# Half-step local-attention transformer blocks around a global per-head attention

A Trainium2 kernel in Tile, and a series of changes to it. Each change is traced through the code, then its result is given.

The eight batches of `x` stay in SBUF while `ffn(False)`, `global_attention()` and `ffn(True)` update them in place. Each `ffn` runs two generators, `first` over even batches and `second` over odd ones, and the `live` loop interleaves their code one yield at a time with `first` ahead by `LAG` segments. A layer is windowed attention (`front`, `scores`, `values`, `turn`, `project`) followed by `glu`, with matmuls and transposes on TensorE into the PSUM tags `ps1` and `ps2`, evacuation on ScalarE and VectorE, and elementwise work on those two and GpSimd. Some tags carry the stream index `k`, while `u`, `o`, `pT`, `t2` and the PSUM tags are shared by both streams. Semaphores are generated from tile accesses, and a tile holds one of its tag's slots from its first write until its last reader is done.

## The inputs

The reference program's inputs, by name, type and shape:

~~~text
L0_attn_x: float32 [8, 512, 256]
L0_attn_weight: float32 [4096, 256]
L0_ffn_wqkv: float32 [2, 256, 1536]
L0_ffn_q_scale: float32 [2, 64]
L0_ffn_k_scale: float32 [2, 64]
L0_ffn_wo: float32 [2, 512, 256]
L0_ffn_ln_g: float32 [2, 256]
L0_ffn_ln_b: float32 [2, 256]
L0_ffn_w1: float32 [2, 256, 1364]
L0_ffn_b1: float32 [2, 1364]
L0_ffn_w2: float32 [2, 682, 256]
L0_ffn_b2: float32 [2, 256]
~~~

## The kernel

This version passes the check below.

~~~python
from contextlib import ExitStack
import concourse.bass as bass
import concourse.tile as tile
from concourse import mybir
from concourse.masks import make_identity
from concourse._compat import with_exitstack
F32 = mybir.dt.float32
AF = mybir.ActivationFunctionType
ALU = mybir.AluOpType
AX = mybir.AxisListType
PSUM = bass.MemoryType.PSUM
P = 128
B, N, D = 8, 512, 256
NT = N // P
DEPTH, HEADS, DH, WINDOW = 2, 8, 64, 128
INNER = HEADS * DH
NPAIR = HEADS // 2
HID = int(D * 4 * 2 / 3)
NHC = -(-HID // P)
LAST = HID - (NHC - 1) * P
QK_SCALE = 8.0
AH, AHD = 16, 16
NEG = -1.0e30
LAG = 6
NVEC = 4 + 2 * NHC
@with_exitstack
def macaron(ctx: ExitStack, tc: tile.TileContext, x, weight, wqkv, wo, w1, w2, b2, vecs, qk_scales, rotary, out):
    nc = tc.nc
    const = ctx.enter_context(tc.tile_pool(name="const", bufs=1))
    xpool = ctx.enter_context(tc.tile_pool(name="xpool", bufs=1))
    wpool = ctx.enter_context(tc.tile_pool(name="wpool", bufs=1))
    small = ctx.enter_context(tc.tile_pool(name="small", bufs=4))
    ypool = ctx.enter_context(tc.tile_pool(name="ypool", bufs=2))
    zpool = ctx.enter_context(tc.tile_pool(name="zpool", bufs=2))
    ps1 = ctx.enter_context(tc.tile_pool(name="ps1", bufs=4, space=PSUM))
    ps2 = ctx.enter_context(tc.tile_pool(name="ps2", bufs=2, space=PSUM))
    xs = []
    for b in range(B):
        xs.append(xpool.tile([P, NT, D], F32, tag=f"x{b}", name=f"x{b}"))
    def load_x(b):
        nc.sync.dma_start(out=xs[b], in_=x[b].rearrange("(t p) c -> p t c", p=P))
    def load_weights(pool, l):
        wq = pool.tile([P, 2, 3 * INNER], F32, tag=f"wqkv{l}", name=f"wqkv{l}")
        for part in range(3):
            cols = slice(part * INNER, (part + 1) * INNER)
            nc.sync.dma_start(out=wq[:, :, cols], in_=wqkv[l, :, cols].rearrange("(k p) f -> p k f", p=P))
        o = pool.tile([P, NPAIR, D], F32, tag=f"wo{l}", name=f"wo{l}")
        nc.sync.dma_start(out=o, in_=wo[l].rearrange("(k p) f -> p k f", p=P))
        up = pool.tile([P, 2, 2 * HID], F32, tag=f"w1{l}", name=f"w1{l}")
        nc.sync.dma_start(out=up, in_=w1[l].rearrange("(k p) f -> p k f", p=P))
        down = pool.tile([P, NHC, D], F32, tag=f"w2{l}", name=f"w2{l}")
        nc.gpsimd.memset(down[:, NHC - 1, :], 0.0)
        full = (NHC - 1) * P
        nc.sync.dma_start(out=down[:, : NHC - 1, :], in_=w2[l, :full, :].rearrange("(k p) f -> p k f", p=P))
        nc.sync.dma_start(out=down[:LAST, NHC - 1, :], in_=w2[l, full:, :])
        nc.sync.dma_start(out=down[LAST : LAST + 1, NHC - 1, :], in_=b2[l : l + 1, :])
        return wq, o, up, down
    load_x(0)
    load_x(1)
    weights = [load_weights(wpool, 0), None]
    tabs, vec = [], []
    for l in range(DEPTH):
        tab = const.tile([P, NT, 2, 2, DH], F32, tag=f"tab{l}", name=f"tab{l}")
        nc.scalar.dma_start(out=tab.rearrange("p t a s d -> p (t a s d)"), in_=rotary)
        sc = zpool.tile([P, 2, 2, DH], F32, tag=f"z{l}", name="sc")
        nc.scalar.dma_start(out=sc.rearrange("p a s d -> p (a s d)"), in_=qk_scales[l : l + 1, :].partition_broadcast(P))
        ve = const.tile([P, NVEC], F32, tag=f"vec{l}", name=f"vec{l}")
        nc.scalar.dma_start(out=ve, in_=vecs[l])
        vec.append(ve)
        for t in range(NT):
            nc.gpsimd.tensor_mul(tab[:, t], tab[:, t], sc)
        tabs.append(tab)
    ident = const.tile([P, P], F32, tag="ident")
    make_identity(nc, ident)
    nhalf = const.tile([P, 2 * HEADS], F32, tag="nhalf")
    nc.gpsimd.memset(nhalf, -0.5)
    mask = const.tile([P, 2, P], F32, tag="mask")
    nc.gpsimd.memset(mask, 0.0)
    nc.gpsimd.affine_select(
        out=mask[:, 0, :], in_=mask[:, 0, :], compare_op=ALU.is_ge, fill=NEG, base=0, pattern=[[1, P]], channel_multiplier=-1
    )
    nc.gpsimd.affine_select(
        out=mask[:, 1, :], in_=mask[:, 1, :], compare_op=ALU.is_ge, fill=NEG, base=0, pattern=[[-1, P]], channel_multiplier=1
    )
    def layernorm_stats(halves):
        mv = small.tile([P, NT, 2], F32, tag="mv")
        for t, pieces in enumerate(halves):
            st = small.tile([P, len(pieces), 6], F32, tag="bnst")
            for i, piece in enumerate(pieces):
                nc.vector.bn_stats(st[:, i, :], piece)
            nc.vector.bn_aggr(mv[:, t, :], st.rearrange("p a b -> p (a b)"))
        ve = small.tile([P, NT], F32, tag="ve")
        nc.vector.tensor_scalar_add(ve, mv[:, :, 1], 1e-5)
        rstd = small.tile([P, NT], F32, tag="rstd")
        nc.gpsimd.tensor_tensor(rstd, ve, nhalf[:, :NT], ALU.pow)
        return mv, rstd
    def normalize(dst, src, mv, rstd, t):
        nc.vector.tensor_scalar(dst, src, mv[:, t, 0:1], rstd[:, t : t + 1], ALU.subtract, ALU.mult)
    def layernorm(src, k):
        mv, rstd = layernorm_stats([[src[:, t, :]] for t in range(NT)])
        y = ypool.tile([P, NT, D], F32, tag=f"y{k}", name="y")
        for t in range(NT):
            normalize(y[:, t, :], src[:, t, :], mv, rstd, t)
        return y
    def transposed(src, c):
        pt = ps1.tile([P, NT, P], F32, tag="ps1")
        for t in range(NT):
            nc.tensor.transpose(pt[:, t, :], src[:, t, c * P : (c + 1) * P], ident)
        return pt.rearrange("p t q -> p (t q)")
    def shifted(src, k):
        z = zpool.tile([P, N + 1], F32, tag=f"z{k}", name="z")
        nc.gpsimd.memset(z[:, 0:1], 0.0)
        nc.vector.tensor_copy(z[:, 1:], transposed(src, 1))
        return z
    def attention(work, k, y, l):
        wqkv_sb, wo_sb = weights[l][:2]
        z0 = zpool.tile([P, N + 1], F32, tag=f"z{k}", name="z0")
        nc.scalar.copy(z0[:, :N], transposed(y, 0))
        z1 = shifted(y, k)
        y1 = ypool.tile([P, NT, D], F32, tag=f"y{k}", name="y1")
        kT, v = {}, {}
        def front(t):
            tok = slice(t * P, (t + 1) * P)
            qk = ps2.tile([P, 2, INNER], F32, tag="ps2")
            vp = ps1.tile([P, INNER], F32, tag="ps1")
            for part, dst in ((0, qk[:, 0, :]), (1, qk[:, 1, :]), (2, vp)):
                for c, z in ((0, z0), (1, z1)):
                    nc.tensor.matmul(
                        dst, lhsT=z[:, tok], rhs=wqkv_sb[:, c, part * INNER : (part + 1) * INNER], start=(c == 0), stop=(c == 1)
                    )
            vt = work.tile([P, INNER], F32, tag=f"v{k}", name="vt", bufs=3)
            nc.scalar.copy(vt, vp)
            v[t] = vt
            t2 = work.tile([P, 2, HEADS, 2, DH // 2], F32, tag="t2", bufs=1)
            nc.scalar.activation(t2.rearrange("p s h a d -> p (s h a d)"), qk.rearrange("p s f -> p (s f)"), AF.Square)
            ss = small.tile([P, 2 * HEADS], F32, tag="ss")
            nc.vector.reduce_sum(ss, t2.rearrange("p s h a d -> p (s h) (a d)"), axis=AX.X)
            nc.vector.tensor_scalar_max(ss, ss, 1e-24)
            rn = small.tile([P, 2 * HEADS], F32, tag="rn")
            nc.gpsimd.tensor_tensor(rn, ss, nhalf, ALU.pow)
            qn = work.tile([P, 2, HEADS, 2, DH // 2], F32, tag=f"qn{k}", name="qn", bufs=1)
            nc.vector.tensor_mul(
                qn.rearrange("p s h a d -> p (s h) (a d)"),
                qk.rearrange("p s (h d) -> p (s h) d", d=DH),
                rn.unsqueeze(2).to_broadcast([P, 2 * HEADS, DH]),
            )
            half = DH // 2
            tb = tabs[l][:, t]
            for a in range(2):
                nc.gpsimd.tensor_mul(
                    t2[:, :, :, a, :],
                    qn[:, :, :, 1 - a, :],
                    tb[:, 1, :, a * half : (a + 1) * half].unsqueeze(2).to_broadcast([P, 2, HEADS, half]),
                )
            qf = qn.rearrange("p s h a d -> p s h (a d)")
            nc.vector.tensor_mul(qf, qf, tb[:, 0].unsqueeze(2).to_broadcast([P, 2, HEADS, DH]))
            nc.vector.tensor_add(qn, qn, t2)
            return qn
        def scores(t, qn):
            qT = work.tile([P, NPAIR, P], F32, tag=f"qT{k}", name="qT", bufs=1)
            kt = work.tile([P, NPAIR, P], F32, tag=f"kT{k}", name="kt", bufs=2)
            for s, dst in ((0, qT), (1, kt)):
                pt = ps1.tile([P, NPAIR, P], F32, tag="ps1")
                for pr in range(NPAIR):
                    nc.tensor.transpose(pt[:, pr, :], qn[:, s, 2 * pr : 2 * pr + 2].rearrange("p h a d -> p (h a d)"), ident)
                if s == 0:
                    nc.vector.tensor_copy(dst, pt)
                else:
                    nc.scalar.copy(dst, pt)
            kT[t] = kt
            blocks = [1] if t == 0 else [0, 1]
            lo, nk = blocks[0], len(blocks)
            probs = []
            rsum = small.tile([P, HEADS], F32, tag="rs")
            for g in range(2):
                sp = ps2.tile([P, 2, 2, 2, P], F32, tag="ps2")
                for i in range(2):
                    for j in blocks:
                        for par in range(2):
                            rows = slice(par * DH, (par + 1) * DH)
                            nc.tensor.matmul(
                                sp[:, par, i, j, :],
                                lhsT=qT[rows, 2 * g + i, :],
                                rhs=kT[t - 1 + j][rows, 2 * g + i, :],
                                start=True,
                                stop=True,
                            )
                pr_ = work.tile([P, 4, nk, P], F32, tag=f"p{k}", name="pr_", bufs=2)
                spv = sp.rearrange("p a i j k -> p (a i) j k")[:, :, lo:, :].rearrange("p h j k -> p h (j k)")
                prv = pr_.rearrange("p h j k -> p h (j k)")
                mk = mask[:, lo:, :].rearrange("p j k -> p (j k)").unsqueeze(1).to_broadcast([P, 4, nk * P])
                nc.vector.tensor_add(prv, spv, mk)
                nmax = small.tile([P, 4], F32, tag="nmax")
                nc.vector.tensor_reduce(nmax, prv, AX.X, ALU.max, negate=True)
                for h in range(4):
                    hd = 4 * g + 2 * (h % 2) + h // 2
                    nc.scalar.activation(
                        prv[:, h, :], prv[:, h, :], AF.Exp, bias=nmax[:, h : h + 1], accum_out=rsum[:, hd : hd + 1]
                    )
                probs.append(pr_)
            return probs, rsum
        def values(t, probs, rsum):
            nk = min(t, 1) + 1
            po = ps1.tile([P, HEADS, DH], F32, tag="ps1")
            parts = [(g, par) for g in range(2) for par in range(2)]
            turned = []
            for n in range(len(parts) + 2):
                if n < len(parts):
                    g, par = parts[n]
                    pt = ps1.tile([P, 2, nk, P], F32, tag="ps1")
                    for i in range(2):
                        for j in range(nk):
                            nc.tensor.transpose(pt[:, i, j, :], probs[g][:, 2 * par + i, j, :], ident)
                    pT = work.tile([P, 2, nk, P], F32, tag="pT", bufs=3)
                    nc.scalar.copy(pT, pt)
                    turned.append(pT)
                if n >= 2:
                    g, par = parts[n - 2]
                    for i in range(2):
                        hd = 2 * (2 * g + i) + par
                        for j in range(nk):
                            nc.tensor.matmul(
                                po[:, hd, :],
                                lhsT=turned[n - 2][:, i, j, :],
                                rhs=v[t - nk + 1 + j][:, hd * DH : (hd + 1) * DH],
                                start=(j == 0),
                                stop=(j == nk - 1),
                            )
            rinv = small.tile([P, HEADS], F32, tag="ri")
            nc.vector.reciprocal(rinv, rsum)
            o = work.tile([P, NPAIR, P], F32, tag="o", bufs=2)
            nc.vector.tensor_mul(
                o.rearrange("p a (h d) -> p (a h) d", d=DH), po, rinv.unsqueeze(2).to_broadcast([P, HEADS, DH])
            )
            return o
        def turn(o):
            pt = ps1.tile([P, NPAIR, P], F32, tag="ps1")
            for pr in range(NPAIR):
                nc.tensor.transpose(pt[:, pr, :], o[:, pr, :], ident)
            nc.scalar.copy(o, pt)
        def project(t, oT):
            py = ps1.tile([P, D], F32, tag="ps1")
            for pr in range(NPAIR):
                nc.tensor.matmul(py, lhsT=oT[:, pr, :], rhs=wo_sb[:, pr, :], start=(pr == 0), stop=(pr == NPAIR - 1))
            nc.vector.tensor_add(y1[:, t, :], py, y[:, t, :])
        qn = front(0)
        yield
        for t in range(NT):
            if t > 0:
                turn(o)
            probs, rsum = scores(t, qn)
            if t > 0:
                project(t - 1, o)
            yield
            if t + 1 < NT:
                qn = front(t + 1)
                yield
            o = values(t, probs, rsum)
            yield
        turn(o)
        yield
        project(NT - 1, o)
        return y1
    def glu(work, k, y1, l, xb, last):
        w1_sb, w2_sb = weights[l][2:]
        z = shifted(y1, k)
        sh = ps1.tile([P, NT, P], F32, tag="ps1")
        for t in range(NT):
            nc.tensor.transpose(sh[:, t, :], z[:, t * P : (t + 1) * P], ident)
        mv, rstd = layernorm_stats([[y1[:, t, :P], sh[:, t, :]] for t in range(NT)])
        hn = ypool.tile([P, NT, D], F32, tag=f"y{k}", name="hn")
        for t in range(NT):
            normalize(hn[:, t, :P], y1[:, t, :P], mv, rstd, t)
            normalize(hn[:, t, P:], sh[:, t, :], mv, rstd, t)
        yield
        hT = []
        for c in range(2):
            h = zpool.tile([P, N + 1], F32, tag=f"z{k}", name="h")
            nc.vector.tensor_scalar(
                h[:, :N], transposed(hn, c), vec[l][:, c : c + 1], vec[l][:, 2 + c : 3 + c], ALU.mult, ALU.add
            )
            hT.append(h)
        us = []
        for m in range(NHC):
            n = P if m < NHC - 1 else LAST
            if m % 2 == 0:
                u2 = work.tile([P, 2, N], F32, tag="u", bufs=3)
                us.append(u2)
            u = us[-1][:, m % 2, :]
            if n < P:
                nc.gpsimd.memset(u, 1.0)
            ag = ps2.tile([P, 2, N], F32, tag="ps2")
            for s in (1, 0):
                for c in range(2):
                    at = s * HID + m * P
                    nc.tensor.matmul(
                        ag[:n, s, :], lhsT=w1_sb[:, c, at : at + n], rhs=hT[c][:, :N], start=(c == 0), stop=(c == 1)
                    )
            bias = vec[l][:, 4:].rearrange("p (s m) -> p s m", s=2)
            nc.scalar.activation(u[:n], ag[:n, 1, :], AF.Gelu, bias=bias[:n, 1, m : m + 1])
            nc.vector.scalar_tensor_tensor(u[:n], ag[:n, 0, :], bias[:n, 0, m : m + 1], u[:n], ALU.add, ALU.mult)
            if m % 2 == 1:
                yield
        y2 = ypool.tile([P, NT, D], F32, tag=f"y{k}", name="y2")
        for t in range(NT):
            py = ps1.tile([P, D], F32, tag="ps1")
            for m in range(NHC):
                nc.tensor.matmul(
                    py,
                    lhsT=us[m // 2][:, m % 2, t * P : (t + 1) * P],
                    rhs=w2_sb[:, m, :],
                    start=(m == 0),
                    stop=(m == NHC - 1),
                )
            nc.vector.tensor_add(y2[:, t, :], py, y1[:, t, :])
            if last:
                nc.vector.scalar_tensor_tensor(xb[:, t, :], y2[:, t, :], 0.5, xb[:, t, :], ALU.mult, ALU.add)
            if t % 2 == 1:
                yield
        return y2
    def ffn(store):
        def stream(work, k, batches):
            for b in batches:
                y = layernorm(xs[b], k)
                yield
                for l in range(DEPTH):
                    y1 = yield from attention(work, k, y, l)
                    y = yield from glu(work, k, y1, l, xs[b], l == DEPTH - 1)
                if store:
                    nc.sync.dma_start(out=out[b].rearrange("(t p) c -> p t c", p=P), in_=xs[b])
        with tc.tile_pool(name="work", bufs=2) as work, tc.tile_pool(name="w_1", bufs=1) as w_1:
            weights[1] = load_weights(w_1, 1)
            if not store:
                for b in range(2, B):
                    load_x(b)
            first, second = stream(work, 0, range(0, B, 2)), stream(work, 1, range(1, B, 2))
            for _ in range(LAG):
                next(first)
            live = [second, first]
            while live:
                for s in list(live):
                    try:
                        next(s)
                    except StopIteration:
                        live.remove(s)
    def global_attention():
        with tc.tile_pool(name="gwork", bufs=2) as work, tc.tile_pool(name="gw", bufs=1) as gw:
            wa = []
            for hp in range(AH // 2):
                w = gw.tile([P, 2, 2, D], F32, tag=f"wa{hp}", name=f"wa{hp}")
                for c in range(2):
                    nc.sync.dma_start(
                        out=w[:, c],
                        in_=weight[hp * 2 * D : (hp + 1) * 2 * D, :].rearrange("(h c p) f -> c p h f", h=2, p=P)[c],
                    )
                wa.append(w)
            for b in range(B):
                k = b % 2
                y = layernorm(xs[b], k)
                zT = []
                for c in range(2):
                    z = zpool.tile([P, N + 1], F32, tag=f"z{k}", name="z")
                    nc.vector.tensor_copy(z[:, :N], transposed(y, c))
                    zT.append(z)
                hT = work.tile([P, AH // 4, N], F32, tag="hT", bufs=2)
                for t in range(NT):
                    pad = work.tile([P, AH, 32], F32, tag="pad", bufs=2)
                    nc.gpsimd.memset(pad, 0.0)
                    nc.gpsimd.tensor_copy(pad[:, :, :AHD], y[:, t, :].rearrange("p (h d) -> p h d", d=AHD))
                    pt = ps1.tile([P, AH // 4, P], F32, tag="ps1")
                    for g in range(AH // 4):
                        nc.tensor.transpose(pt[:, g, :], pad[:, 4 * g : 4 * g + 4, :].rearrange("p h d -> p (h d)"), ident)
                    nc.scalar.copy(hT[:, :, t * P : (t + 1) * P], pt)
                for hp in range(AH // 2):
                    es = []
                    rsum = small.tile([P, 2, NT], F32, tag="rsum")
                    for i in range(2):
                        e = work.tile([P, NT, N], F32, tag="e", bufs=4)
                        es.append(e)
                    for s in range(NT):
                        for i in range(2):
                            h = 2 * hp + i
                            rows = slice(32 * (h % 4), 32 * (h % 4) + AHD)
                            sp = ps1.tile([P, N], F32, tag="ps1")
                            nc.tensor.matmul(
                                sp, lhsT=hT[rows, h // 4, s * P : (s + 1) * P], rhs=hT[rows, h // 4, :], start=True, stop=True
                            )
                            nc.scalar.activation(
                                es[i][:, s, :], sp, AF.Exp, scale=1.0 / AHD**0.5, accum_out=rsum[:, i, s : s + 1]
                            )
                    rinv = small.tile([P, 2, NT], F32, tag="rinv")
                    nc.vector.reciprocal(rinv, rsum)
                    xw = work.tile([P, NT, 2, D], F32, tag="xw", bufs=2)
                    for s in range(NT):
                        pv = ps1.tile([P, 2 * D], F32, tag="ps1")
                        for c in range(2):
                            nc.tensor.matmul(
                                pv,
                                lhsT=zT[c][:, s * P : (s + 1) * P],
                                rhs=wa[hp][:, c].rearrange("p h f -> p (h f)"),
                                start=(c == 0),
                                stop=(c == 1),
                            )
                        nc.vector.tensor_copy(xw[:, s].rearrange("p h f -> p (h f)"), pv)
                    for i in range(2):
                        for t in range(NT):
                            pa = ps2.tile([P, D], F32, tag="ps2")
                            for s in range(NT):
                                nc.tensor.matmul(
                                    pa, lhsT=es[i][:, s, t * P : (t + 1) * P], rhs=xw[:, s, i, :], start=(s == 0), stop=(s == NT - 1)
                                )
                            nc.vector.scalar_tensor_tensor(
                                xs[b][:, t, :], pa, rinv[:, i, t : t + 1], xs[b][:, t, :], ALU.mult, ALU.add
                            )
    ffn(False)
    global_attention()
    ffn(True)
def _rotary():
    import numpy as np
    f32 = np.float32
    idx = np.arange(0, DH, 2, dtype=f32)
    inv_freq = (f32(1.0) / f32(10000.0) ** (idx / f32(DH))).astype(f32)
    t = np.arange(N, dtype=f32)
    freqs = (t[:, None] * inv_freq[None, :]).astype(f32)
    freqs = np.concatenate([freqs, freqs], axis=-1)
    base = ((idx + f32(0.4 * DH)) / f32(1.4 * DH)).astype(f32)
    power = ((t - f32(N // 2)) / f32(WINDOW // 2)).astype(f32)
    scale = (base[None, :] ** power[:, None]).astype(f32)
    scale = np.concatenate([scale, scale], axis=-1)
    cos, sin = np.cos(freqs), np.sin(freqs)
    sin = np.concatenate([-sin[:, : DH // 2], sin[:, DH // 2 :]], axis=-1)
    tab = np.stack([cos * scale * f32(QK_SCALE), cos / scale, sin * scale * f32(QK_SCALE), sin / scale], axis=1)
    return np.ascontiguousarray(tab.reshape(NT, P, 4 * DH).transpose(1, 0, 2).reshape(P, NT * 4 * DH).astype(f32))
def kernel(**inputs):
    import numpy as np
    import concourse.bacc as bacc
    from concourse.bass_utils import run_bass_kernel_spmd
    a = {k.replace("L0_ffn_", "").replace("L0_attn_", ""): np.ascontiguousarray(v) for k, v in inputs.items()}
    def by_partition(u):
        n = -(-u.shape[1] // P)
        u = np.pad(u, ((0, 0), (0, n * P - u.shape[1])))
        return u.reshape(DEPTH, n, P).transpose(0, 2, 1)
    vecs = np.concatenate([by_partition(u) for u in (a["ln_g"], a["ln_b"], a["b1"][:, :HID], a["b1"][:, HID:])], axis=2)
    qs, ks, half = a["q_scale"], a["k_scale"], DH // 2
    scales = np.concatenate([qs, ks, qs[:, half:], qs[:, :half], ks[:, half:], ks[:, :half]], axis=1)
    arrays = {
        "x": a["x"],
        "weight": a["weight"],
        "wqkv": a["wqkv"],
        "wo": a["wo"],
        "w1": a["w1"],
        "w2": a["w2"],
        "b2": a["b2"],
        "vecs": np.ascontiguousarray(vecs),
        "qk_scales": np.ascontiguousarray(scales),
        "rotary": _rotary(),
    }
    nc = bacc.Bacc("TRN2", target_bir_lowering=False, num_devices=1)
    feeds, args = {}, []
    for name, v in arrays.items():
        feeds[f"in_{name}_dram"] = v
        args.append(nc.dram_tensor(f"in_{name}_dram", v.shape, mybir.dt.from_np(v.dtype), kind="ExternalInput").ap())
    args.append(nc.dram_tensor("out_dram", a["x"].shape, F32, kind="ExternalOutput").ap())
    with tile.TileContext(nc) as tc:
        macaron(tc, *args)
    r = run_bass_kernel_spmd(nc, [feeds], core_ids=[0])
    return r.results[0]["out_dram"]
~~~

## The check

Each version is built for the chip and then run in the instruction-level simulator with its race detector on. The run must end, and the outputs must be finite and agree with the reference within bounds. A version can fail by a data race (a PSUM bank conflict among them), a semaphore race, a deadlock, NaN or inf, wrong values, a read of memory that it has not written, or a refusal by the build. The simulator fills memory that was never written with NaN and refuses most reads of bytes that still belong to an earlier tile. Tile gives a tile its slot at its first write; tiles of one tag take their slots in the order in which the code first writes them, while other ready work may be reordered; a deadlock over slots is found when the kernel is built.

## Change 1, to the kernel above

~~~diff
--- before.py
+++ after.py
@@ -21,7 +21,7 @@
 QK_SCALE = 8.0
 AH, AHD = 16, 16
 NEG = -1.0e30
-LAG = 6
+LAG = 1
 NVEC = 4 + 2 * NHC
 @with_exitstack
 def macaron(ctx: ExitStack, tc: tile.TileContext, x, weight, wqkv, wo, w1, w2, b2, vecs, qk_scales, rotary, out):
~~~

The change lowers `LAG` from 6 to 1, so the `second` stream starts one yield behind `first` instead of six. Two things are to be checked: whether the three slots of tag `u`, shared by both streams, can always serve the `glu` calls in the order their tiles are first written, and whether the two `o` slots suffice for tiles both streams hold across yields.

`glu` makes three `u` tiles per call, one per yield, under `if m % 2 == 0:` over six chunks. The down projection reads all of `us` for every `t`, and at `LAG = 1` the two streams' `py` tiles of `t` 0 and 1 hold the four `ps1` slots until a third tile is read, so a call releases none of its three tiles before its third has been written. With `LAG = 1` and `live = [second, first]`, the streams enter `glu` one segment apart. First writes of tag `u` come as first's tile 0, second's tile 0, first's tile 1, second's tile 1, first's tile 2.

The first three take all three slots, and second's tile 1 waits. First's two tiles need first's tile 2, which stands behind second's tile 1 in the tag's order. Second's tile 0 needs second's tile 1 itself. The circle is closed. Second's chunks 2 and 3 also keep both `ps2` slots, because their Gelu has nowhere to write.

For `o`, `values(t)` fills one tile, and `turn` and `project` consume it before that stream's next `values`. Each stream holds at most one, so two slots suffice. The build cannot get past `u`.

Verdict: it deadlocks.

Result: the version deadlocked.

~~~text
DeadlockException: Deadlock detected!
Tile u2_1413 (needed by I-1419, InstActivation from kernel.py::300) is waiting for a slot of tag 'u' of pool 'work' (bufs=3); all of that tag's slots are held by u2_1354, u2_1383, u2_1398.
Tile ag_1429 (needed by I-1430, InstMatmult from kernel.py::296) is waiting for a slot of tag 'ps2' of pool 'ps2' (bufs=2); all of that tag's slots are held by ag_1414, ag_1421.
Tile py_1494 (needed by I-1495, InstMatmult from kernel.py::308) is waiting for a slot of tag 'ps1' of pool 'ps1' (bufs=4); all of that tag's slots are held by py_1461, py_1469, py_1478, py_1486.
If the tiles on a line above must be live at the same time, raise bufs= for their tag or give some of them another tag.
  line 464, in kernel: with tile.TileContext(nc) as tc:
~~~

## Change 2, to the kernel above

~~~diff
--- before.py
+++ after.py
@@ -296,9 +296,10 @@
                     nc.tensor.matmul(
                         ag[:n, s, :], lhsT=w1_sb[:, c, at : at + n], rhs=hT[c][:, :N], start=(c == 0), stop=(c == 1)
                     )
+            gl = work.tile([P, N], F32, tag="gl", bufs=1)
             bias = vec[l][:, 4:].rearrange("p (s m) -> p s m", s=2)
-            nc.scalar.activation(u[:n], ag[:n, 1, :], AF.Gelu, bias=bias[:n, 1, m : m + 1])
-            nc.vector.scalar_tensor_tensor(u[:n], ag[:n, 0, :], bias[:n, 0, m : m + 1], u[:n], ALU.add, ALU.mult)
+            nc.scalar.activation(gl[:n], ag[:n, 1, :], AF.Gelu, bias=bias[:n, 1, m : m + 1])
+            nc.vector.scalar_tensor_tensor(u[:n], ag[:n, 0, :], bias[:n, 0, m : m + 1], gl[:n], ALU.add, ALU.mult)
             if m % 2 == 1:
                 yield
         y2 = ypool.tile([P, NT, D], F32, tag=f"y{k}", name="y2")
@@ -372,7 +373,7 @@
                         nc.tensor.transpose(pt[:, g, :], pad[:, 4 * g : 4 * g + 4, :].rearrange("p h d -> p (h d)"), ident)
                     nc.scalar.copy(hT[:, :, t * P : (t + 1) * P], pt)
                 for hp in range(AH // 2):
-                    es = []
+                    es, ris = [], []
                     rsum = small.tile([P, 2, NT], F32, tag="rsum")
                     for i in range(2):
                         e = work.tile([P, NT, N], F32, tag="e", bufs=4)
~~~

The change sends the Gelu result to a new one-slot `work` tile `gl`, which the multiply into `u` then reads, and adds an unused list `ris`. Two things are to be checked: whether rows `LAST` and up of `u` still hold 1.0 when the down projection reads them, and whether `gl` fits in SBUF beside every pool open during `ffn`.

For `m = 5`, `n` is `LAST`, 42, and `nc.gpsimd.memset(u, 1.0)` fills all 128 rows of that half of the tile. Gelu now writes `gl[:n]`, and the multiply writes only `u[:n]` after the memset. Rows 42 to 127 keep 1.0, so row 42 still picks up `b2` and the later rows meet zeros of `w2_sb`. This place holds.

Per partition, without any rounding, `const` takes 9,920 bytes, `xpool` 32,768, `wpool` 33,440, `small` 1,536, `ypool` 16,384, `zpool` 8,208 and the old tags of `work` 75,776. That is 178,032. Layer 1's weights in `w_1` are another 33,440, giving 211,472. The Trainium skill's SBUF page leaves 224 minus 16, so about 208 KiB, and about 1,300 bytes remain.

`gl` is `[P, N]` in float32, 2,048 bytes, and belongs to `work`, which is open around `w_1`. The sum becomes 213,520, which is about 700 bytes too many, and `w_1`, opened last, cannot be placed.

Verdict: the build refuses it.

Result: the version was refused by the build.

~~~text
ValueError: Not enough space for pool "w_1" with 32.65625 kb per partition, max_allocated=0 in MemoryType.SB. There was 31.625 kb per partition left
  Pool allocated at kernel.py:332
  line 466, in kernel: macaron(tc, *args)
~~~

## Change 3, to the kernel above

~~~diff
--- before.py
+++ after.py
@@ -21,7 +21,7 @@
 QK_SCALE = 8.0
 AH, AHD = 16, 16
 NEG = -1.0e30
-LAG = 6
+LAG = 1
 NVEC = 4 + 2 * NHC
 @with_exitstack
 def macaron(ctx: ExitStack, tc: tile.TileContext, x, weight, wqkv, wo, w1, w2, b2, vecs, qk_scales, rotary, out):
@@ -62,7 +62,7 @@
     for l in range(DEPTH):
         tab = const.tile([P, NT, 2, 2, DH], F32, tag=f"tab{l}", name=f"tab{l}")
         nc.scalar.dma_start(out=tab.rearrange("p t a s d -> p (t a s d)"), in_=rotary)
-        sc = zpool.tile([P, 2, 2, DH], F32, tag=f"z{l}", name="sc")
+        sc = const.tile([P, 2, 2, DH], F32, tag=f"scales{l}", name=f"scales{l}")
         nc.scalar.dma_start(out=sc.rearrange("p a s d -> p (a s d)"), in_=qk_scales[l : l + 1, :].partition_broadcast(P))
         ve = const.tile([P, NVEC], F32, tag=f"vec{l}", name=f"vec{l}")
         nc.scalar.dma_start(out=ve, in_=vecs[l])
@@ -96,7 +96,7 @@
         return mv, rstd
     def normalize(dst, src, mv, rstd, t):
         nc.vector.tensor_scalar(dst, src, mv[:, t, 0:1], rstd[:, t : t + 1], ALU.subtract, ALU.mult)
-    def layernorm(src, k):
+    def layernorm(src, k=""):
         mv, rstd = layernorm_stats([[src[:, t, :]] for t in range(NT)])
         y = ypool.tile([P, NT, D], F32, tag=f"y{k}", name="y")
         for t in range(NT):
@@ -152,7 +152,7 @@
                     qn[:, :, :, 1 - a, :],
                     tb[:, 1, :, a * half : (a + 1) * half].unsqueeze(2).to_broadcast([P, 2, HEADS, half]),
                 )
-            qf = qn.rearrange("p s h a d -> p s h (a d)")
+            qf, tf = (u.rearrange("p s h a d -> p s h (a d)") for u in (qn, t2))
             nc.vector.tensor_mul(qf, qf, tb[:, 0].unsqueeze(2).to_broadcast([P, 2, HEADS, DH]))
             nc.vector.tensor_add(qn, qn, t2)
             return qn
@@ -199,46 +199,42 @@
                     )
                 probs.append(pr_)
             return probs, rsum
-        def values(t, probs, rsum):
+        def values(t, probs):
             nk = min(t, 1) + 1
             po = ps1.tile([P, HEADS, DH], F32, tag="ps1")
-            parts = [(g, par) for g in range(2) for par in range(2)]
-            turned = []
-            for n in range(len(parts) + 2):
-                if n < len(parts):
-                    g, par = parts[n]
+            for g, pr_ in enumerate(probs):
+                pT = work.tile([P, 4, nk, P], F32, tag="pT", bufs=1)
+                for a in range(2):
                     pt = ps1.tile([P, 2, nk, P], F32, tag="ps1")
                     for i in range(2):
                         for j in range(nk):
-                            nc.tensor.transpose(pt[:, i, j, :], probs[g][:, 2 * par + i, j, :], ident)
-                    pT = work.tile([P, 2, nk, P], F32, tag="pT", bufs=3)
-                    nc.scalar.copy(pT, pt)
-                    turned.append(pT)
-                if n >= 2:
-                    g, par = parts[n - 2]
-                    for i in range(2):
+                            nc.tensor.transpose(pt[:, i, j, :], pr_[:, 2 * a + i, j, :], ident)
+                    if a == 0:
+                        nc.vector.tensor_copy(pT[:, 0:2], pt)
+                    else:
+                        nc.scalar.copy(pT[:, 2:4], pt)
+                for i in range(2):
+                    for par in range(2):
                         hd = 2 * (2 * g + i) + par
                         for j in range(nk):
                             nc.tensor.matmul(
                                 po[:, hd, :],
-                                lhsT=turned[n - 2][:, i, j, :],
+                                lhsT=pT[:, 2 * par + i, j, :],
                                 rhs=v[t - nk + 1 + j][:, hd * DH : (hd + 1) * DH],
                                 start=(j == 0),
                                 stop=(j == nk - 1),
                             )
+            return po
+        def project(t, po, rsum):
             rinv = small.tile([P, HEADS], F32, tag="ri")
             nc.vector.reciprocal(rinv, rsum)
-            o = work.tile([P, NPAIR, P], F32, tag="o", bufs=2)
-            nc.vector.tensor_mul(
-                o.rearrange("p a (h d) -> p (a h) d", d=DH), po, rinv.unsqueeze(2).to_broadcast([P, HEADS, DH])
-            )
-            return o
-        def turn(o):
+            o = work.tile([P, HEADS, DH], F32, tag="o", bufs=1)
+            nc.vector.tensor_mul(o, po, rinv.unsqueeze(2).to_broadcast([P, HEADS, DH]))
             pt = ps1.tile([P, NPAIR, P], F32, tag="ps1")
             for pr in range(NPAIR):
-                nc.tensor.transpose(pt[:, pr, :], o[:, pr, :], ident)
-            nc.scalar.copy(o, pt)
-        def project(t, oT):
+                nc.tensor.transpose(pt[:, pr, :], o[:, 2 * pr : 2 * pr + 2, :].rearrange("p h d -> p (h d)"), ident)
+            oT = work.tile([P, NPAIR, P], F32, tag="oT", bufs=1)
+            nc.scalar.copy(oT, pt)
             py = ps1.tile([P, D], F32, tag="ps1")
             for pr in range(NPAIR):
                 nc.tensor.matmul(py, lhsT=oT[:, pr, :], rhs=wo_sb[:, pr, :], start=(pr == 0), stop=(pr == NPAIR - 1))
@@ -246,20 +242,14 @@
         qn = front(0)
         yield
         for t in range(NT):
-            if t > 0:
-                turn(o)
             probs, rsum = scores(t, qn)
-            if t > 0:
-                project(t - 1, o)
             yield
             if t + 1 < NT:
                 qn = front(t + 1)
                 yield
-            o = values(t, probs, rsum)
+            po = values(t, probs)
             yield
-        turn(o)
-        yield
-        project(NT - 1, o)
+            project(t, po, rsum)
         return y1
     def glu(work, k, y1, l, xb, last):
         w1_sb, w2_sb = weights[l][2:]
@@ -372,7 +362,7 @@
                         nc.tensor.transpose(pt[:, g, :], pad[:, 4 * g : 4 * g + 4, :].rearrange("p h d -> p (h d)"), ident)
                     nc.scalar.copy(hT[:, :, t * P : (t + 1) * P], pt)
                 for hp in range(AH // 2):
-                    es = []
+                    es, ris = [], []
                     rsum = small.tile([P, 2, NT], F32, tag="rsum")
                     for i in range(2):
                         e = work.tile([P, NT, N], F32, tag="e", bufs=4)
~~~

The change sets `LAG` to 1, moves `sc` to `const`, and regroups `values` and `project` so that `po` crosses a yield and `turn` disappears. Two things are to be checked: whether the four `ps1` slots suffice while each stream holds a `po` across its yield, and whether the three `u` slots serve both streams' `glu` calls in first-write order without a circular wait.

In `values` each `pt` leaves its `ps1` slot through one copy, and `po` is first written after two of them. At the yield the only `ps1` tile a stream holds is `po`, which the `tensor_mul` into `o` at the head of `project` reads in its next segment. With both streams' `po` live, two slots remain. `project` has finished with its own `po` before it writes `pt`, and with `pt` before `py`. Taken in code order, four slots suffice.

`glu` still writes three `u` tiles in three successive segments, and the down projection reads all three for each `t`, while at `LAG = 1` the two streams' `py` tiles of `t` 0 and 1 hold the four `ps1` slots until a third tile is read, so none is free before the third is written. `LAG = 1` puts the streams one segment apart: first's tile 0, second's tile 0 and first's tile 1 fill the three slots.

Second's tile 1 is next in the tag's order and waits. First's tile 2 must follow it, and first's two slots wait for that tile. Second's tile 0 waits for second's tile 1. Every holder depends on the waiting write, so no `u` slot is ever released.

Verdict: it deadlocks.

Result: the version deadlocked.

~~~text
DeadlockException: Deadlock detected!
Tile u2_1405 (needed by I-1411, InstActivation from kernel.py::290) is waiting for a slot of tag 'u' of pool 'work' (bufs=3); all of that tag's slots are held by u2_1346, u2_1375, u2_1390.
Tile ag_1421 (needed by I-1422, InstMatmult from kernel.py::286) is waiting for a slot of tag 'ps2' of pool 'ps2' (bufs=2); all of that tag's slots are held by ag_1406, ag_1413.
Tile py_1486 (needed by I-1487, InstMatmult from kernel.py::298) is waiting for a slot of tag 'ps1' of pool 'ps1' (bufs=4); all of that tag's slots are held by py_1453, py_1461, py_1470, py_1478.
If the tiles on a line above must be live at the same time, raise bufs= for their tag or give some of them another tag.
  line 454, in kernel: with tile.TileContext(nc) as tc:
~~~

## Change 4, to the kernel above

~~~diff
--- before.py
+++ after.py
@@ -138,7 +138,7 @@
             nc.vector.tensor_scalar_max(ss, ss, 1e-24)
             rn = small.tile([P, 2 * HEADS], F32, tag="rn")
             nc.gpsimd.tensor_tensor(rn, ss, nhalf, ALU.pow)
-            qn = work.tile([P, 2, HEADS, 2, DH // 2], F32, tag=f"qn{k}", name="qn", bufs=1)
+            qn = work.tile([P, 2, HEADS, 2, DH // 2], F32, tag=f"qk{k}", name="qn", bufs=2)
             nc.vector.tensor_mul(
                 qn.rearrange("p s h a d -> p (s h) (a d)"),
                 qk.rearrange("p s (h d) -> p (s h) d", d=DH),
~~~

The change renames the tag of `qn` in `front` from `qn{k}` to `qk{k}` and gives it two slots instead of one. Two things are to be checked: whether the second slot for each stream fits in SBUF beside all pools open during `ffn`, and whether each `qn` keeps its slot until the transposes in `scores` have read it.

`qn` has shape `[P, 2, HEADS, 2, DH // 2]`, which is 1,024 float32 values or 4,096 bytes per partition. The tag carries `k`, so a second slot is added twice, 8,192 bytes in `work`. Before that, the pools open in `ffn` take, without rounding, 9,920 (`const`), 32,768 (`xpool`), 33,440 (`wpool`), 1,536 (`small`), 16,384 (`ypool`), 8,208 (`zpool`), 75,776 (`work`) and 33,440 (`w_1`): 211,472 bytes.

The Trainium skill's SBUF page gives 224 KiB less 16 KiB of descriptor scratch, about 212,800 bytes. Only about 1,300 are free, and the new sum is 219,664, over by about 6,800. `w_1` is opened inside `work` and comes last, so the space for layer 1's weights is what is missing.

As to lifetime, `attention` calls `scores(t, qn)` before `front(t + 1)`, and the transposes in `scores` are the last readers of that `qn`. A tile keeps its slot until they finish, under the new tag as well. The order is sound, but the kernel is not built.

Verdict: the build refuses it.

Result: the version was refused by the build.

~~~text
ValueError: Not enough space for pool "w_1" with 32.65625 kb per partition, max_allocated=0 in MemoryType.SB. There was 25.625 kb per partition left
  Pool allocated at kernel.py:331
  line 465, in kernel: macaron(tc, *args)
~~~

## Change 5, to the kernel above

~~~diff
--- before.py
+++ after.py
@@ -21,7 +21,7 @@
 QK_SCALE = 8.0
 AH, AHD = 16, 16
 NEG = -1.0e30
-LAG = 6
+LAG = 1
 NVEC = 4 + 2 * NHC
 @with_exitstack
 def macaron(ctx: ExitStack, tc: tile.TileContext, x, weight, wqkv, wo, w1, w2, b2, vecs, qk_scales, rotary, out):
@@ -30,8 +30,8 @@
     xpool = ctx.enter_context(tc.tile_pool(name="xpool", bufs=1))
     wpool = ctx.enter_context(tc.tile_pool(name="wpool", bufs=1))
     small = ctx.enter_context(tc.tile_pool(name="small", bufs=4))
-    ypool = ctx.enter_context(tc.tile_pool(name="ypool", bufs=2))
-    zpool = ctx.enter_context(tc.tile_pool(name="zpool", bufs=2))
+    ypool = ctx.enter_context(tc.tile_pool(name="ypool", bufs=4))
+    zpool = ctx.enter_context(tc.tile_pool(name="zpool", bufs=4))
     ps1 = ctx.enter_context(tc.tile_pool(name="ps1", bufs=4, space=PSUM))
     ps2 = ctx.enter_context(tc.tile_pool(name="ps2", bufs=2, space=PSUM))
     xs = []
~~~

The change lowers `LAG` from 6 to 1 and raises `ypool` and `zpool` from two slots per tag to four. Two things are to be checked: whether the enlarged pools fit in SBUF together with `work` and `w_1` during `ffn`, and whether the three slots of `u` can serve both streams' `glu` calls in first-write order without a circular wait.

`ypool` has tags `y0` and `y1` of 4,096 bytes per tile, so four slots each cost 32,768 bytes instead of 16,384. `zpool` has `z0` and `z1` of 513 float32 values, 2,052 bytes, so its share grows from 8,208 to 16,416. With `const` 9,920, `xpool` 32,768, `wpool` 33,440, `small` 1,536 and `work` 75,776, the sum is 202,624 before `w_1`. The Trainium skill's SBUF page leaves about 208 KiB, so about 10,200 bytes remain. `w_1` holds `wqkv`, `wo`, `w1` and `w2` of layer 1, 12,288 + 4,096 + 10,912 + 6,144 = 33,440 bytes, and does not fit.

The `u` tag is a second fault. At `LAG = 1`, first's tile 0, second's tile 0 and first's tile 1 fill its three slots. Second's tile 1 waits ahead of first's tile 2, and no call releases a tile before its third exists. That circle belongs to scheduling, done on leaving `with tile.TileContext(nc) as tc:`. Pool space is claimed earlier, inside `macaron`, so the missing room for `w_1` stops the build first.

Verdict: the build refuses it.

Result: the version was refused by the build.

~~~text
ValueError: Not enough space for pool "w_1" with 32.65625 kb per partition, max_allocated=0 in MemoryType.SB. There was 9.5 kb per partition left
  Pool allocated at kernel.py:331
  line 465, in kernel: macaron(tc, *args)
~~~

## Change 6, to the kernel above

~~~diff
--- before.py
+++ after.py
@@ -246,11 +246,7 @@
         qn = front(0)
         yield
         for t in range(NT):
-            if t > 0:
-                turn(o)
             probs, rsum = scores(t, qn)
-            if t > 0:
-                project(t - 1, o)
             yield
             if t + 1 < NT:
                 qn = front(t + 1)
~~~

The change removes the `turn(o)` and `project(t - 1, o)` calls from the token loop of `attention`, leaving the pair after the loop. Two things are to be checked: whether every `y1[:, t, :]` is written before `glu` reads `y1`, and whether each `o` that `values` returns reaches the output projection before the name is rebound.

`y1` is a `[P, NT, D]` tile, and its only writer is the line `nc.vector.tensor_add(y1[:, t, :], py, y[:, t, :])` in `project`. The one call left is `project(NT - 1, o)`, so of the four token blocks only `y1[:, 3, :]` is written. `glu` then calls `shifted(y1, k)`, whose `transposed(src, 1)` transposes columns 128 to 255 of all four blocks, and `layernorm_stats` reads `y1[:, t, :P]` for every `t`. Blocks 0, 1 and 2 have no write for these reads to follow. In the first layer of a stream's first batch `y` still holds one slot of its `ypool` tag, so `y1` sits in the other, which nothing has filled.

`values` returns an `o` for each of the four values of `t`. With no call between, `o = values(t, probs, rsum)` rebinds the name three times, and only the tile of `t = 3` reaches `turn` and `project`. The attention results of 384 of the 512 tokens are dropped, and `glu` reads unwritten memory in their place.

Verdict: it reads memory that it has not written, or goes out of bounds.

Result: the version read memory that it had not written, or went out of bounds.

~~~text
RuntimeError: Attempt to read data for sbuf tensor y1_199 (id: 41) accessed memory that's uninitialized
~~~
